# A change to a kernel

A Trainium2 kernel in raw Bass. Each change is traced through the code before it is run; then its result is given, and at the end why.

## The inputs

From the reference program:

~~~python
kernel_name = 'mk_flamingo_gated_d2_seqx_r8_8fa4c2'
~~~

The reference program's inputs, by name, type and shape:

~~~text
x: float32 [4, 256, 128]
ctx_1024: float32 [4, 1601, 128]
itok_BxSx64_0_2047: int32 [4, 256, 64]
g_xattn: float32 [2]
g_ffn: float32 [2]
L0_xattn_W_q: float32 [128, 128]
L0_xattn_W_kv_down: float32 [128, 128]
L0_xattn_W_kv_up: float32 [256, 128]
L0_xattn_W_out: float32 [128, 128]
L0_ffn_W1: float32 [128, 512]
L0_ffn_b1: float32 [512]
L0_ffn_quantum_phases: float32 [512]
L0_ffn_quantum_weights_real: float32 [512]
L0_ffn_quantum_weights_imag: float32 [512]
L0_ffn_W2: float32 [512, 128]
L0_ffn_b2: float32 [128]
L1_xattn_Wq: float32 [128, 1024]
L1_xattn_bq: float32 [1024]
L1_xattn_Wk: float32 [128, 1024]
L1_xattn_bk: float32 [1024]
L1_xattn_Wv: float32 [128, 1024]
L1_xattn_bv: float32 [1024]
L1_xattn_Wo: float32 [1024, 128]
L1_xattn_bo: float32 [128]
L1_xattn_ln_gamma: float32 [128]
L1_xattn_ln_beta: float32 [128]
L1_ffn_w_gate: int32 [384, 128]
L1_ffn_w_up: int32 [384, 128]
L1_ffn_w_down: int32 [128, 384]
~~~

## The kernel

This version passes the check below. Parts that the changes do not touch are left out, as marked.

~~~python
from contextlib import ExitStack
import numpy as np
import concourse.bass as bass
from concourse import mybir
F32 = mybir.dt.float32
F32R = mybir.dt.float32r
BF16 = mybir.dt.bfloat16
I32 = mybir.dt.int32
ALU = mybir.AluOpType
ACT = mybir.ActivationFunctionType
AX = mybir.AxisListType
P = 128
B, SQ, SKV = 4, 256, 1601
ROWS = B * SQ
NT = ROWS // P
QT = SQ // P
EPS = 1e-5
PI = float(np.pi)
H0, HD0, PICK, KEYS0 = 16, 8, 64, 256
KT0 = KEYS0 // P
PARTS = [range(0, 11), range(11, 22), range(22, 33), range(33, 44), range(44, 54), range(54, 64)]
NP = len(PARTS)
SCALE0 = HD0 ** -0.5
GROUPS = 4
GH = H0 // GROUPS
GW = GH * HD0
NEVER = -1e30
BLOCKS = -(-SKV // KEYS0)
H1, HD1 = 16, 64
PAIRS = H1 // 2
IT = B * PAIRS
SCALE1 = HD1 ** -0.5
NK = -(-SKV // P)
TK = SKV // NK
LASTK = SKV - (NK - 1) * TK
SPAD = SKV + 1
CHUNK = [(0, 402), (402, 400), (802, 400), (1202, 400)]
NC = len(CHUNK)
MAXAT = [(5, 1), (5, 2), (6, 0), (6, 1), (6, 2), (7, 0), (7, 1), (7, 2), (8, 0), (8, 1), (8, 2),
         (9, 0), (9, 1), (9, 2), (10, 0), (10, 1)]
VG = -(-NK // 4)
PACK = 3 * P + 2
PACKO = P + 1
F0, FC0 = 512, 4
F1, FC1 = 384, 3
MAGIC = 1.5 * 2.0 ** 23
TWO_PI_HI = 6.28125
TWO_PI_LO = 2 * np.pi - 6.28125
PI_DOWN = 3.1415925
def program(nc, x, ctxT, ctx0, idx, gates, wq4, wk4, select, wdT, wvT, woT, w1, b1, theta, wre, wim, w2, b2,
            wqkv, wout, bo, gamma, beta, wgT, wupT, wdnT, out):
    with ExitStack() as stack:
        def sb(name, shape, dt=F32):
            return stack.enter_context(nc.sbuf_tensor(name, shape, dt))
        def sem(name):
            return stack.enter_context(nc.semaphore(name))
        early = ExitStack()
        def eb(name, shape, dt=F32):
            return early.enter_context(nc.sbuf_tensor(name, shape, dt))
        X = sb("X", [P, NT, P])
        XN = sb("XN", [P, NT, P])
        XNT = sb("XNT", [P, ROWS])
# ... lines 63 to 79 left out
        Y = sb("Y", [P, NT, P])
# ... lines 81 to 87 left out
        QM = eb("QM", [P, 2, H0, P], F32R)
# ... lines 89 to 109 left out
        GC = eb("GC", [P, KEYS0])
        GCKV = eb("GCKV", [P, KEYS0])
# ... lines 112 to 120 left out
        AT = eb("AT", [P, FC0, ROWS])
# ... lines 122 to 125 left out
        KB = sb("KB", [P, 2, 2, SPAD], F32R)
        QB = sb("QB", [P, 2, 2, SQ], F32R)
        VH = sb("VH", [P, 2, NK, 2, P], F32R)
        VL = sb("VL", [P, 2, NK, 2, P], F32R)
        CT = sb("CT", [P, SPAD])
        WP = sb("WP", [P, 2, PACK])
        XB = sb("XB", [P, SQ])
        WO = sb("WO", [P, 2, PACKO])
        KA = sb("KA", [P, 2, 2, SPAD], F32R)
        QA = sb("QA", [P, 2, 2, SQ], F32R)
        PR = sb("PR", [P, 2, 2 * SQ])
        PH = sb("PH", [P, 2, 2 * SQ], F32R)
        PL = sb("PL", [P, 2, 2 * SQ], F32R)
# ... lines 139 to 144 left out
        ONR = sb("ONR", [P, SQ])
        ON = sb("ON", [P, SQ])
        PS = stack.enter_context(nc.psum_tensor("PS", [P, 8, 512], F32))
# ... lines 148 to 199 left out
        def outside(engine):
            engine.wait_ge(s_flag, 1)
            return engine.value_load(flag[0:1, 0:1], min_val=0, max_val=1)
        def all_blocks(engine, before, tile_start, block, tile_end, after=lambda: None):
            with engine.If(outside(engine) >= 1):
                before()
                with engine.Fori(0, B) as b:
                    with engine.Fori(0, QT) as q:
                        t = b * QT + q
                        tile_start(t)
                        with engine.Fori(0, BLOCKS) as j:
                            block(b, t, j, t * BLOCKS + j)
                        tile_end(t)
                after()
        def nothing(*_):
            pass
        ALLP = AT[:, :, :].rearrange("p f n -> p (f n)").rearrange("p (h k) -> p h k", k=KEYS0)
        JOBS = [("c", 0, 0), ("c", 0, 1), *[("k", g, n) for g in range(GROUPS) for n in range(2)],
                ("v", 0, 0), ("v", 0, 1), *[("q", g, n) for g in range(GROUPS) for n in range(2)]]
        def masked_q(engine, t, u):
            q = Q0[:, :, bass.ds(t * P, P)]
            return engine.tensor_tensor(
                QM[:, u, :, :].rearrange("p (g h) n -> p g h n", g=GROUPS),
                q.rearrange("p g (o n) -> p g o n", o=1).to_broadcast([P, GROUPS, GH, P]),
                sel[:, 0:GH].rearrange("p (a h o) -> p a h o", a=1, o=1)
                .to_broadcast([P, GROUPS, GH, P]), ALU.mult)
        def ln_vector(v, k, src, dst):
# ... lines 227 to 231 left out
            v.wait_ge(s_ln, 2 * NT * (k + 1))
            v.tensor_scalar(std[:, :], mv[:, :, 1], EPS, None, ALU.add).then_inc(s_var, 1)
            v.wait_ge(s_std, k + 1)
            v.reciprocal(rstd[:, :], std[:, :]).then_inc(s_rstd, 1)
# ... lines 236 to 239 left out
        def ln_scalar(a, k):
            a.wait_ge(s_var, k + 1)
            a.activation(std[:, :], std[:, :], ACT.Sqrt).then_inc(s_std, 1)
        def transpose_tensor(pe, k, ln):
            pe.wait_ge(s_xn, NT * (ln + 1))
            for n in range(2):
                if k:
                    pe.wait_ge(s_xnt, 2 * k)
                for t in range(4 * n, 4 * n + 4):
                    last = pe.transpose(PS[:, 6 + n, (t % 4) * P:(t % 4 + 1) * P], XN[:, t, :],
                                        ident[:, :])
                last.then_inc(s_tp, 1)
        def transpose_scalar(a, k):
            for n in range(2):
                a.wait_ge(s_tp, 2 * k + n + 1)
                a.activation(XNT[:, 512 * n:512 * (n + 1)], PS[:, 6 + n, :], ACT.Copy)\
                    .then_inc(s_xnt, 1)
# ... lines 257 to 279 left out
            def reload():
                sp.wait_ge(s_x0, NT)
                sp.dma_start(X[:, :, :], x.rearrange("(t p) d -> p t d", p=P)).then_inc(g_xl, 16)
            def load_block(b, t, j, n):
                sp.wait_ge(g_go, n + 1)
                sp.dma_start(GC[:, :], ctx0[b, :, bass.ds(j * KEYS0, KEYS0)]).then_inc(g_ctx, 16)
            all_blocks(sp, reload, nothing, load_block, nothing)
            def met():
                sp.wait_ge(s_xnt, 6)
            def load_batch(b):
                if b:
                    sp.dma_start(CT[:, :], ctxT[b]).then_inc(s_ct, 16)
                sp.dma_start(XB[:, :], XNT[:, bass.ds(b * SQ, SQ)]).then_inc(s_ct, 16)
                sp.wait_ge(s_ct, 32 * (b + 1))
            def load_pair(g, u):
                sp.dma_start(WP[:, u, :], wqkv[g]).then_inc(s_wp[u], 16)
            def load_out(g, u):
                sp.dma_start(WO[:, u, :], wout[g]).then_inc(s_wo[u], 16)
            def duplicate(s, u):
                for half, (k0, k1) in enumerate(((0, CHUNK[2][0]), (CHUNK[2][0], SPAD))):
                    sp.wait_ge(s_kh, NC * s + 2 * half + 2)
                    for h in range(2):
                        sp.dma_start(KA[HD1:P, u, h, k0:k1].bitcast(F32),
                                     KA[0:HD1, u, h, k0:k1].bitcast(F32)).then_inc(s_dup[u][half], 16)
                    if half == 0:
                        sp.dma_start(QB[0:HD1, u, :, :].bitcast(F32),
                                     QA[0:HD1, u, :, :].bitcast(F32)).then_inc(s_dup[u][half], 16)
# ... lines 307 to 382 left out
            def low_part(i, u, kt):
                n = NK * i + kt
                pool.wait_ge(s_pr, n + 1)
                if not (isinstance(n, int) and n < 2):
                    pool.wait_ge(s_pvl, n - 1)
                m = TK if kt < NK - 1 else LASTK
                c = (u + kt) % 2
                pool.tensor_tensor(PL[0:m, c, :], PR[0:m, c, :], PH[0:m, c, :].bitcast(F32),
                                   ALU.subtract).then_inc(s_pl, 1)
# ... lines 392 to 400 left out
        def _(pe):
            pe.wait_ge(s_w0, 16 * 7)
            for n, (what, g, half) in enumerate(JOBS):
# ... lines 404 to 407 left out
                if n >= 6:
# ... lines 409 to 411 left out
                    else:
                        pe.wait_ge(s_prol, n - 7 if last_what == "k" else n - 9)
                if n == 2:
                    pe.wait_ge(s_proe, 2)
                if what == "q" and g == half == 0:
                    pe.wait_ge(s_xnt, 2)
                if what == "v":
                    for t in range(4 * half, 4 * half + 4):
                        last = pe.matmul(PS[:, bank, (t % 4) * P:(t % 4 + 1) * P],
                                         CKV[:, t * P:(t + 1) * P], w0[:, 1, :], start=True, stop=True)
                else:
                    weights, source = {"c": (w0[:, 0, :], C0), "k": (wk[:, g, :], CKV),
                                       "q": (wq[:, g, :], XNT[:, :])}[what]
# ... lines 425 to 428 left out
            def count_part(t, part):
                pe.wait_ge(s_oh, NP * t + part + 1)
                if part == 0 and not (isinstance(t, int) and t == 0):
                    pe.wait_ge(s_nv, t)
                for k in PARTS[part]:
                    last = pe.matmul(PS[:, 6, 0:KEYS0], identb[:, :], onehot[:, k, :],
                                     start=(k == 0), stop=(k == PICK - 1))
                last.then_inc(s_cnt, 1)
            def scores0(t, b, u, hp):
                n = 8 * t + hp
                if hp == 0:
                    pe.wait_ge(s_qm, t + 1)
                if not (isinstance(n, int) and n < 2):
                    pe.wait_ge(s_t0, n - 1)
                for r in range(2):
                    last = pe.matmul(PS[:, hp % 2, r * KEYS0:(r + 1) * KEYS0],
                                     QM[:, u, 2 * hp + r, :],
                                     K0[:, (2 * hp + r) // GH, bass.ds(b * KEYS0, KEYS0)],
                                     start=True, stop=True)
                last.then_inc(s_s0, 1)
            def turn0(t, hp):
                n = 8 * t + hp
                pe.wait_ge(s_p0, n + 1)
                if not (isinstance(n, int) and n < 2):
                    pe.wait_ge(s_pts, n - 1)
                for r in range(2):
                    for kt in range(KT0):
                        c = (r * KT0 + kt) * P
                        last = pe.transpose(PS[:, 2 + hp % 2, c:c + P],
                                            P0[:, hp % 2, r, kt * P:(kt + 1) * P], ident[:, :])
                last.then_inc(s_pt, 1)
# ... lines 460 to 472 left out
            def turn_out0(t):
                pe.wait_ge(s_on0, 2 * t + 2)
                if not (isinstance(t, int) and t == 0):
                    pe.wait_ge(s_x0, t)
                pe.transpose(PS[:, 7, 0:P], O0[:, :, :].rearrange("p h e -> p (h e)"), ident[:, :])\
                    .then_inc(s_ot, 1)
            def project0(t):
                pe.wait_ge(s_ots, t + 1)
                pe.matmul(PS[:, 7, P:2 * P], O0T[:, :], w0[:, 2, :], start=True, stop=True)\
                    .then_inc(s_y0, 1)
            def attend0(t, u, batch, before=None, after=None):
                for hp in range(8):
                    if hp < 7:
                        scores0(t, batch, u, hp + 1)
                    elif after is not None:
                        scores0(t + 1, after, 1 - u, 0)
                    if after is not None and hp < NP:
                        count_part(t + 1, hp)
                    if hp:
                        turn0(t, hp)
                        out0(t, batch, hp - 1)
                    else:
                        if before is not None:
                            out0(t - 1, before, 7)
                        turn0(t, hp)
                    if before is not None and hp == 1:
                        turn_out0(t - 1)
                    if before is not None and hp == 2:
                        project0(t - 1)
            for part in range(NP):
                count_part(0, part)
            pe.wait_ge(s_range, 1)
# ... lines 505 to 558 left out
            def project(t):
                pe.wait_ge(g_norm, t + 1)
                pe.transpose(PS[:, 7, 0:P], O0[:, :, :].rearrange("p h e -> p (h e)"), ident[:, :])\
                    .then_inc(g_ot, 1)
                pe.wait_ge(g_ots, t + 1)
                pe.matmul(PS[:, 7, P:2 * P], O0T[:, :], w0[:, 2, :], start=True, stop=True)\
                    .then_inc(g_y, 1)
# ... lines 566 to 569 left out
            def second(n):
                f, half = n // 2, n % 2
                pe.wait_ge(s_act, n + 1)
                for t in range(4 * half, 4 * half + 4):
                    last = pe.matmul(PS[:, 2 + half, (t % 4) * P:(t % 4 + 1) * P],
                                     AT[:, f, t * P:(t + 1) * P], W2[:, f, :],
                                     start=(f == 0 and t % 4 == 0), stop=(f == FC0 - 1),
                                     skip_group_check=True)
                if f == FC0 - 1:
                    last.then_inc(s_fy, 1)
# ... lines 580 to 590 left out
            MAXB, SCB, OB, PJ = (0, 1), (2, 3), (4, 5), (6, 7)
            def side(s, u):
                def later(i):
                    return not (isinstance(i, int) and i <= 0)
                def q():
                    pe.wait_ge(s_wp[u], 16 * (s // 2 + 1) if isinstance(s, int) else
                               8 * (s - u) + 16)
                    if later(s):
                        pe.wait_ge(s_vl, VG * s - 1)
                    pe.matmul(PS[:, PJ[0], 0:SQ], WP[:, u, 0:P], XB[:, :], start=True, stop=True)\
                        .then_inc(s_qp, 1)
                def k(c):
                    def go():
                        if c == 0:
                            if later(s):
                                pe.wait_ge(s_vl, VG * s)
                        elif c == 1:
                            pe.wait_ge(s_ql, s + 1)
                            pe.wait_ge(s_qh, s + 1)
                        else:
                            pe.wait_ge(s_kl, NC * s + c - 1)
                        k0, n = CHUNK[c]
                        pe.matmul(PS[:, PJ[1 - c % 2], 0:n], WP[:, u, P:2 * P], CT[:, k0:k0 + n],
                                  start=True, stop=True).then_inc(s_kp, 1)
                    return go
                def v(g):
                    def go():
                        if g == 0:
                            pe.wait_ge(s_kl, NC * s + NC)
                        elif g == 1:
                            if not (isinstance(s, int) and s < 2):
                                pe.wait_ge(s_ya, s - 1)
                        else:
                            pe.wait_ge(s_vl, VG * s + g - 1)
                        for kt in range(4 * g, min(4 * g + 4, NK)):
                            m = TK if kt < NK - 1 else LASTK
                            last = pe.matmul(PS[0:m, PJ[g % 2], (kt % 4) * P:(kt % 4 + 1) * P],
                                             CT[:, kt * TK:kt * TK + m], WP[:, u, 2 * P:3 * P],
# ... lines 629 to 631 left out
                def m(n):
                    def go():
# ... lines 634 to 638 left out
                        if n in (0, 8):
                            each = 32 if n else 48
                            pe.wait_ge(s_dup[u][n // 8], each * (s // 2 + 1) if isinstance(s, int)
                                       else each // 2 * (s - u) + each)
                        if n >= 2 or later(s):
                            pe.wait_ge(s_mr, 16 * s + n - 1)
# ... lines 645 to 648 left out
                def rows():
                    pe.wait_ge(s_nl, s + 1)
                    for n in range(2 * QT):
                        last = pe.transpose(PS[0:2, MAXB[0], n * P:(n + 1) * P], negsplit[:, n, :],
                                            ident[:, :])
                    last.then_inc(s_nt, 1)
                return q, k, v, m, rows
            def scores(i, u, kt):
# ... lines 657 to 660 left out
                if not (isinstance(n, int) and n < 2):
                    pe.wait_ge(s_pr, n - 1)
                m = TK if kt < NK - 1 else LASTK
                bank = SCB[(u + kt) % 2]
                for h in range(2):
# ... lines 666 to 670 left out
            def values_high(i, u, kt, h):
                if h == 0:
# ... lines 673 to 675 left out
                    if kt == 0 and not (isinstance(i, int) and i < 2):
                        pe.wait_ge(s_nr, i - 1)
                m = TK if kt < NK - 1 else LASTK
                o = PS[:, OB[u], h * SQ:(h + 1) * SQ]
                p = PH[0:m, (u + kt) % 2, h * SQ:(h + 1) * SQ]
# ... lines 681 to 686 left out
            def values_low(i, u, kt):
                pe.wait_ge(s_pl, NK * i + kt + 1)
                m = TK if kt < NK - 1 else LASTK
                for h in range(2):
                    last = pe.matmul(PS[:, OB[u], h * SQ:(h + 1) * SQ], VH[0:m, u, kt, h, :],
                                     PL[0:m, (u + kt) % 2, h * SQ:(h + 1) * SQ], start=False,
                                     stop=(kt == NK - 1), skip_group_check=True)
                last.then_inc(s_pvl, 1)
            def project_pair(i, u):
                pe.wait_ge(s_wo[u], 16 * (i // 2 + 1) if isinstance(i, int) else 8 * (i - u) + 16)
                pe.wait_ge(s_bv, i + 1)
                if isinstance(i, int) and i >= IT - 2:
                    pe.wait_ge(s_vl, VG * IT)
                    pe.wait_ge(s_ya, i)
                else:
                    pe.wait_ge(s_kl, NC * i + 2 * NC + 3)
                for qt in range(QT):
                    last = pe.matmul(PS[:, PJ[1], qt * P:(qt + 1) * P], ON[:, qt * P:(qt + 1) * P],
                                     WO[:, u, 0:P], start=True, stop=True)
                last.then_inc(s_po, 1)
            def step(i, u, first=False, last=False):
                after = {(n, place): [] for n in range(NK) for place in range(3)}
                if not last:
# ... lines 710 to 717 left out
                    after[NK - 2, 2].append(rows)
                    after[NK - 1, 2].append(lambda: scores(i + 1, 1 - u, 0))
                if not first:
                    after[6, 0].insert(0, lambda: project_pair(i - 1, 1 - u))
                for kt in range(NK):
                    if kt + 1 < NK:
# ... lines 724 to 746 left out
            scores(0, 0, 0)
            step(0, 0, first=True)
            with pe.Fori(0, IT // 2 - 1) as j:
                step(2 * j + 1, 1)
# ... lines 751 to 756 left out
            def down(n):
                c, half = n // 2, n % 2
                pe.wait_ge(s_ht, n + 1)
                for t in range(4 * half, 4 * half + 4):
                    last = pe.matmul(PS[:, 4 + half, (t % 4) * P:(t % 4 + 1) * P],
                                     AT[:, c, t * P:(t + 1) * P],
                                     wf[:, 2 * F1 + c * P:2 * F1 + (c + 1) * P],
                                     start=(c == 0 and t % 4 == 0), stop=(c == FC1 - 1),
                                     skip_group_check=True)
                if c == FC1 - 1:
                    last.then_inc(s_fy, 1)
# ... lines 768 to 774 left out
                          XNT[:, 512 * half:512 * half + 512], start=True, stop=True).then_inc(s_g, 1)
                if n >= 2:
                    down(n - 2)
            for n in range(2 * FC1 - 2, 2 * FC1):
                down(n)
        @block.scalar
        def _(a):
            a.wait_ge(s_gate, 16)
            a.activation(gate[:, :], graw[:, :], ACT.Tanh).then_inc(s_tanh, 1)
            for n, (what, g, half) in enumerate(JOBS):
                if n == 6:
                    ln_scalar(a, 0)
                    transpose_scalar(a, 0)
                a.wait_ge(s_pro, n + 1)
                cols = slice(512 * half, 512 * half + 512)
                dst = {"c": CKV[:, cols], "k": K0[:, g, cols], "q": Q0[:, g, cols].bitcast(F32R),
                       "v": V0[:, :, :].rearrange("p t n -> p (t n)")[:, cols]}[what]
                a.activation(dst, PS[:, n % 6, :], ACT.Copy).then_inc(s_proe, 1)
            def log_counts(t):
                a.wait_ge(s_c1, t + 1)
                a.activation(logc[:, :], count1[:, :], ACT.Ln).then_inc(s_log, 1)
            def exps0(t, u, hp):
                n = 8 * t + hp
                a.wait_ge(s_nb, n + 1)
                if not (isinstance(n, int) and n < 2):
                    a.wait_ge(s_pt, n - 1)
                if hp == 0 and not (isinstance(t, int) and t < 2):
                    a.wait_ge(s_rec, 2 * t - 2)
                for r in range(2):
                    h = 2 * hp + r
                    last = a.activation(P0[:, hp % 2, r, :], T0[:, hp % 2, r, :], ACT.Exp,
                                        bias=nb0[:, h:h + 1], accum_out=sum0[:, u, h:h + 1])
                last.then_inc(s_p0, 1)
            def store0(t, hp):
                n = 8 * t + hp
                a.wait_ge(s_pt, n + 1)
                if not (isinstance(n, int) and n < 2):
                    a.wait_ge(s_o0, n - 1)
                a.activation(P0T[:, hp % 2, :, :, :].rearrange("p r k n -> p (r k n)"),
                             PS[:, 2 + hp % 2, :], ACT.Copy).then_inc(s_pts, 1)
            def store_out0(t):
                a.wait_ge(s_ot, t + 1)
                a.activation(O0T[:, :], PS[:, 7, 0:P], ACT.Copy).then_inc(s_ots, 1)
            def attend0(t, u, first=False, last=False):
                for hp in range(8):
                    if hp == NP and not last:
                        log_counts(t + 1)
                    if hp < 7:
                        exps0(t, u, hp + 1)
                    elif not last:
                        exps0(t + 1, 1 - u, 0)
                    store0(t, hp)
                    if hp == 1 and not first:
                        store_out0(t - 1)
            a.preload_act_table_set("natural_log_exp_and_others")
            log_counts(0)
            exps0(0, 0, 0)
            attend0(0, 0, first=True)
            with a.Fori(0, NT // 2 - 1) as j:
                attend0(2 * j + 1, 1)
                attend0(2 * j + 2, 0)
            attend0(NT - 1, 1, last=True)
            store_out0(NT - 1)
            def block(b, t, j, n):
                a.wait_ge(g_ckv, n + 1)
                a.activation(GCKV[:, :], PS[:, 0, 0:KEYS0], ACT.Copy).then_inc(g_ckvs, 1)
                a.wait_ge(g_kv, n + 1)
                for half in range(2):
                    a.activation(K0[:, 2 * half:2 * half + 2, 0:KEYS0],
                                 PS[:, 2 + half, :].rearrange("p (g k) -> p g k", g=2), ACT.Copy)
                a.activation(V0[:, 0:KT0, :].rearrange("p t n -> p (t n)"), PS[:, 1, 0:KEYS0],
                             ACT.Copy).then_inc(g_kvs, 1)
                a.wait_ge(g_c1, n + 1)
                a.activation(logc[:, :], count1[:, :], ACT.Ln).then_inc(g_log, 1)
                a.wait_ge(g_best, n + 1)
                a.activation(gshrink[:, 1, :], gshrink[:, 0, :], ACT.Exp).then_inc(g_shr, 1)
                for h in range(H0):
                    last = a.activation(ALLP[:, h, :], ALLP[:, h, :], ACT.Exp, bias=gneg[:, h:h + 1],
                                        accum_out=gpart[:, h:h + 1])
                last.then_inc(g_p, 1)
                for hp in range(8):
                    a.wait_ge(g_pt, 8 * n + hp + 1)
                    if hp:
                        a.wait_ge(g_o, 8 * n + hp)
                    a.activation(P0T[:, 0, :, :, :].rearrange("p r k n -> p (r k n)"), PS[:, 1, :],
                                 ACT.Copy).then_inc(g_pts, 1)
            def turned(t):
                a.wait_ge(g_ot, t + 1)
                a.activation(O0T[:, :], PS[:, 7, 0:P], ACT.Copy).then_inc(g_ots, 1)
            all_blocks(a, nothing, nothing, block, turned)
            ln_scalar(a, 1)
            a.wait_ge(s_th, 2)
            a.activation(trig[:, 4:6, :], trig[:, 2:4, :], ACT.Sin).then_inc(s_ths, 1)
            transpose_scalar(a, 1)
            a.wait_ge(s_th, 3)
            for n in range(10):
                if n < 8:
# ... lines 872 to 890 left out
            def side(s, u):
                def q():
                    a.wait_ge(s_qp, s + 1)
                    for h in range(2):
                        last = a.activation(QA[0:HD1, u, h, :], PS[HD1 * h:HD1 * h + HD1, 6, 0:SQ],
                                            ACT.Identity,
                                            bias=WP[HD1 * h:HD1 * h + HD1, u, 3 * P:3 * P + 1])
                    last.then_inc(s_qh, 1)
                def k(c):
                    def go():
                        a.wait_ge(s_kp, NC * s + c + 1)
                        k0, n = CHUNK[c]
                        for h in range(2):
                            last = a.activation(KA[0:HD1, u, h, k0:k0 + n],
                                                PS[HD1 * h:HD1 * h + HD1, 7 - c % 2, 0:n],
                                                ACT.Identity,
                                                bias=WP[HD1 * h:HD1 * h + HD1, u, 3 * P + 1:3 * P + 2])
                        last.then_inc(s_kh, 1)
                    return go
                def v(g):
                    def go():
                        a.wait_ge(s_vp, VG * s + g + 1)
                        k0, k1 = 4 * g, min(4 * g + 4, NK)
                        m = TK if k1 < NK else LASTK
                        a.activation(VH[0:m, u, k0:k1, :, 0:HD1],
                                     PS[0:m, 6 + g % 2, 0:(k1 - k0) * P]
                                     .rearrange("p (k h d) -> p k h d", h=2, d=HD1), ACT.Copy)\
                            .then_inc(s_vs, 1)
                    return go
                return q, k, v
            def exps(i, u, kt):
                n = NK * i + kt
                a.wait_ge(s_sc, n + 1)
                if not (isinstance(n, int) and n < 2):
                    a.wait_ge(s_pv, n - 1)
                    a.wait_ge(s_pl, n - 1)
                m = TK if kt < NK - 1 else LASTK
                c = (u + kt) % 2
                a.activation(PH[0:m, c, :], PS[0:m, 2 + c, :], ACT.Exp, scale=SCALE1).then_inc(s_ph, 1)
                a.activation(PR[0:m, c, :], PS[0:m, 2 + c, :], ACT.Exp, scale=SCALE1).then_inc(s_pr, 1)
            def add_bv(i, u):
                a.wait_ge(s_nr, i + 1)
                a.wait_ge(s_wo[u], 16 * (i // 2 + 1) if isinstance(i, int) else 8 * (i - u) + 16)
                if not (isinstance(i, int) and i == 0):
                    a.wait_ge(s_po, i)
                a.activation(ON[:, :], ONR[:, :], ACT.Identity, bias=WO[:, u, P:P + 1])\
                    .then_inc(s_bv, 1)
            def step(i, u, first=False, last=False):
                pieces = {n: [] for n in range(NK + 1)}
                if not last:
# ... lines 941 to 944 left out
                    for g in range(VG):
                        pieces[9 + g] = [v(g)]
                if not first:
                    pieces[5].append(lambda: add_bv(i - 1, 1 - u))
                for kt in range(NK):
                    exps(i, u, kt)
# ... lines 951 to 956 left out
            for g in range(VG):
                v(g)()
            step(0, 0, first=True)
            with a.Fori(0, IT // 2 - 1) as j:
                step(2 * j + 1, 1)
# ... lines 962 to 973 left out
        def _(v):
            v.wait_ge(s_iota, 1)
            v.tensor_copy(iota[:, :], iota_i[:, :]).then_inc(s_idxf, 1)
            v.wait_ge(s_idx, 16)
            v.tensor_copy(idxf[:, :, :], idxi[:, :, :]).then_inc(s_idxf, 1)
            v.wait_ge(s_x, 16)
            ln_vector(v, 0, X, XN)
            v.wait_ge(s_idxf, 2)
            v.tensor_reduce(flags[:, 0:1], idxf[:, :, :], AX.XY, ALU.max)
            v.tensor_reduce(flags[:, 1:2], idxf[:, :, :], AX.XY, ALU.min).then_inc(g_step, 1)
            v.wait_ge(g_step, 1)
            v.tensor_scalar(flags[:, 3:4], flags[:, 1:2], -1.0, KEYS0 - 1.0, ALU.mult, ALU.add)\
                .then_inc(g_step, 1)
            v.wait_ge(g_step, 2)
            v.tensor_tensor(flags[:, 2:3], flags[:, 0:1], flags[:, 3:4], ALU.max).then_inc(s_range, 1)
            v.wait_ge(s_w0, 16 * 7)
            for n, (what, g, half) in enumerate(JOBS):
                if what in "kq":
                    v.wait_ge(s_proe, n + 1)
                    cols = slice(512 * half, 512 * half + 512)
                    which, dst = (GH, K0[:, g, cols]) if what == "k" else \
                        (GH + 1, Q0[:, g, cols].bitcast(F32R))
                    v.scalar_tensor_tensor(dst, dst.bitcast(F32), sel[:, which:which + 1],
                                           PS[:, n % 6, :], ALU.mult, ALU.add).then_inc(s_prol, 1)
            def picks(t, part):
                if not (isinstance(t, int) and t == 0):
                    v.wait_ge(s_cnt, NP * t - NP + 1 + part)
                for k in PARTS[part]:
                    last = v.tensor_scalar(onehot[:, k, :], iota[:, :], idxf[:, t, k:k + 1]
                                           if isinstance(t, int) else
                                           idxf[:, bass.ds(t, 1), k:k + 1].rearrange("p o n -> p (o n)"),
                                           None, ALU.is_equal)
                last.then_inc(s_oh, 1)
            def read_counts(t):
                v.wait_ge(s_cnt, NP * t + NP)
                if not (isinstance(t, int) and t == 0):
                    v.wait_ge(s_mask, t)
                v.tensor_scalar(count1[:, :], PS[:, 6, 0:KEYS0], 1.0, None, ALU.max).then_inc(s_c1, 1)
                v.tensor_scalar(never[:, :], PS[:, 6, 0:KEYS0], 0.5, NEVER, ALU.is_lt, ALU.mult)\
                    .then_inc(s_nv, 1)
            def make_mask(t, u):
                v.wait_ge(s_log, t + 1)
                v.wait_ge(s_nv, t + 1)
                v.scalar_tensor_tensor(mask[:, u, :], logc[:, :], 1.0 / SCALE0, never[:, :],
                                       ALU.mult, ALU.add).then_inc(s_mask, 1)
            def max0(t, u, hp, more):
                n = 8 * t + hp
                if hp == 0:
                    v.wait_ge(s_mask, t + 1)
                v.wait_ge(s_s0, n + 1)
                if not (isinstance(n, int) and n < 2):
                    v.wait_ge(s_p0, n - 1)
                if more and hp < NP:
                    picks(t + 1, hp)
                if more and hp == NP:
                    read_counts(t + 1)
                if more and hp == NP + 1:
                    make_mask(t + 1, 1 - u)
                for r in range(2):
                    last = v.tensor_tensor_reduce(T0[:, hp % 2, r, :],
                                                  PS[:, hp % 2, r * KEYS0:(r + 1) * KEYS0],
                                                  mask[:, u, :], SCALE0, -3e38, ALU.add, ALU.max,
                                                  mx0[:, 2 * hp + r:2 * hp + r + 1])
                last.then_inc(s_t0, 1)
                v.wait_ge(s_t0, n + 1)
                v.tensor_scalar(nb0[:, 2 * hp:2 * hp + 2], mx0[:, 2 * hp:2 * hp + 2], -1.0, None,
                                ALU.mult).then_inc(s_nb, 1)
            def norm0(t, u, half):
                v.wait_ge(s_p0, 8 * t + 4 * half + 4)
                v.reciprocal(rec0[:, 8 * half:8 * half + 8], sum0[:, u, 8 * half:8 * half + 8])\
                    .then_inc(s_rec, 1)
                v.wait_ge(s_rec, 2 * t + half + 1)
                v.wait_ge(s_o0, 8 * t + 4 * half + 4)
                if half == 0 and not (isinstance(t, int) and t == 0):
                    v.wait_ge(s_ot, t)
                own = PS[:, 4:6, :].rearrange("p b n -> p (b n)")
                own = bass.AP(own.tensor, own.offset + 64 * half, [own.ap[0], [P + HD0, 8], [1, HD0]])
                v.tensor_tensor(O0[:, 8 * half:8 * half + 8, :], own,
                                rec0[:, 8 * half:8 * half + 8].rearrange("p (h o) -> p h o", o=1)
                                .to_broadcast([P, 8, HD0]), ALU.mult).then_inc(s_on0, 1)
            def add0(t):
                v.wait_ge(s_y0, t + 1)
                xt = X[:, bass.ds(t, 1), :].rearrange("p o n -> p (o n)")
                v.scalar_tensor_tensor(xt, PS[:, 7, P:2 * P], gate[:, 0:1], xt, ALU.mult, ALU.add)\
                    .then_inc(s_x0, 1)
            def attend0(t, u, first=False, last=False):
                for hp in range(8):
                    max0(t, u, hp, not last)
                    if hp == 0 and not first:
                        norm0(t - 1, 1 - u, 1)
                    if hp == 3 and not first:
                        add0(t - 1)
                    if hp == 5:
                        norm0(t, u, 0)
            for part in range(NP):
                picks(0, part)
            read_counts(0)
            make_mask(0, 0)
            v.wait_ge(s_rrow, 1)
            v.tensor_reduce(flagrow[0:1, 0:1], PS[0:1, 7, 0:P], AX.X, ALU.max).then_inc(g_step, 1)
            v.wait_ge(g_step, 3)
            v.tensor_scalar(flagrow[0:1, 1:2], flagrow[0:1, 0:1], KEYS0 - 0.5, None, ALU.is_gt)\
                .then_inc(g_step, 1)
            v.wait_ge(g_step, 4)
            v.tensor_copy(flag[0:1, 0:1], flagrow[0:1, 1:2]).then_inc(s_flag, 1)
            v.wait_ge(s_tanh, 1)
            attend0(0, 0, first=True)
            with v.Fori(0, NT // 2 - 1) as j:
                attend0(2 * j + 1, 1)
                attend0(2 * j + 2, 0)
            attend0(NT - 1, 1, last=True)
            norm0(NT - 1, 1, 1)
            add0(NT - 1)
            SO_FAR = 7
            TILE_STEPS, BLOCK_STEPS, END_STEPS = 3, 10, 1
            PER_TILE = TILE_STEPS + BLOCKS * BLOCK_STEPS + END_STEPS
            def done(ins, count):
                ins.then_inc(g_step, 1)
                v.wait_ge(g_step, count)
            def true_picks():
                done(v.tensor_scalar(away[:, :, :], idxf[:, :, :], 0.0, float(SKV), ALU.is_lt,
                                     ALU.mult), 5)
                done(v.tensor_tensor(idxf[:, :, :], idxf[:, :, :], away[:, :, :], ALU.add), 6)
                done(v.tensor_scalar(idxf[:, :, :], idxf[:, :, :], SKV - 1.0, 0.0, ALU.min,
                                     ALU.max), 7)
                v.wait_ge(g_xl, 16)
            def tile_start(t):
                masked_q(v, t, 0).then_inc(g_qm, 1)
                v.tensor_scalar(gbest[:, 1, :], mx0[:, :], 0.0, -3e38, ALU.mult, ALU.add)
                v.memset(gsum[:, :], 0.0).then_inc(g_step, 1)
                v.memset(gacc[:, :, :], 0.0).then_inc(g_step, 1)
                v.tensor_scalar(gidx[:, :], idxf[:, bass.ds(t, 1), :].rearrange("p o k -> p (o k)"),
                                float(KEYS0), None, ALU.add).then_inc(g_step, 1)
            def block(b, t, j, n):
                base = t * PER_TILE + SO_FAR + TILE_STEPS + j * BLOCK_STEPS
                v.wait_ge(g_step, base)
                v.tensor_scalar(gidx[:, :], gidx[:, :], float(KEYS0), None, ALU.subtract)\
                    .then_inc(g_go, 1)
                v.wait_ge(g_go, n + 1)
                for k in range(PICK):
                    last = v.tensor_scalar(onehot[:, k, :], iota[:, :], gidx[:, k:k + 1], None,
                                           ALU.is_equal)
                last.then_inc(g_oh, 1)
# ... lines 1117 to 1124 left out
                v.wait_ge(g_cnt, n + 1)
                v.tensor_scalar(count1[:, :], PS[:, 6, 0:KEYS0], 1.0, None, ALU.max).then_inc(g_c1, 1)
                v.tensor_scalar(never[:, :], PS[:, 6, 0:KEYS0], 0.5, NEVER, ALU.is_lt, ALU.mult)\
                    .then_inc(g_nv, 1)
# ... lines 1129 to 1139 left out
                v.wait_ge(g_t, 8 * n + 8)
                done(v.tensor_scalar(ALLP[:, :, :], ALLP[:, :, :], SCALE0, None, ALU.mult), base + 1)
                done(v.tensor_reduce(mx0[:, :], ALLP[:, :, :], AX.X, ALU.max), base + 2)
                done(v.tensor_tensor(gbest[:, 0, :], mx0[:, :], gbest[:, 1, :], ALU.max), base + 3)
                v.tensor_scalar(gneg[:, :], gbest[:, 0, :], -1.0, None, ALU.mult).then_inc(g_step, 1)
                done(v.tensor_tensor(gshrink[:, 0, :], gbest[:, 1, :], gbest[:, 0, :], ALU.subtract),
                     base + 5)
# ... lines 1147 to 1164 left out
            def tile_end(t):
                base = t * PER_TILE + SO_FAR + PER_TILE
                v.wait_ge(g_step, base - 1)
                done(v.reciprocal(rec0[:, :], gsum[:, :]), base)
                v.tensor_tensor(O0[:, :, :], gacc[:, :, :],
                                rec0[:, :].rearrange("p (h o) -> p h o", o=1)
                                .to_broadcast([P, H0, HD0]), ALU.mult).then_inc(g_norm, 1)
                v.wait_ge(g_y, t + 1)
                xt = X[:, bass.ds(t, 1), :].rearrange("p o n -> p (o n)")
                v.scalar_tensor_tensor(xt, PS[:, 7, P:2 * P], gate[:, 0:1], xt, ALU.mult, ALU.add)\
                    .then_inc(g_x, 1)
            v.wait_ge(s_x0, NT)
            all_blocks(v, true_picks, tile_start, block, tile_end, lambda: v.wait_ge(g_x, NT))
            ln_vector(v, 1, X, XN)
            v.wait_ge(s_ff, 16 * 7)
            links = []
            def chain(ins):
                links.append(1)
                ins.then_inc(s_dv2, 1)
                v.wait_ge(s_dv2, len(links))
            def reduce_angle(dst, src, tmp):
                chain(v.tensor_scalar(tmp, src, 1 / (2 * PI), MAGIC, ALU.mult, ALU.add))
                chain(v.tensor_scalar(tmp, tmp, MAGIC, None, ALU.subtract))
                chain(v.scalar_tensor_tensor(dst, tmp, -TWO_PI_HI, src, ALU.mult, ALU.add))
                chain(v.scalar_tensor_tensor(dst, tmp, -TWO_PI_LO, dst, ALU.mult, ALU.add))
            reduce_angle(trig[:, 1, :], fcol[:, 1, :], trig[:, 0, :])
            chain(v.tensor_scalar(trig[:, 3, :], trig[:, 1, :], PI / 2, None, ALU.add))
            chain(v.tensor_scalar(trig[:, 0, :], trig[:, 3, :], PI, -2 * PI, ALU.is_gt, ALU.mult))
            chain(v.tensor_tensor(trig[:, 3, :], trig[:, 3, :], trig[:, 0, :], ALU.add))
# ... lines 1194 to 1203 left out
            chain(v.tensor_tensor(trig[:, 0, :], trig[:, 0, :], fcol[:, 3, :], ALU.mult))
            chain(v.tensor_scalar(trig[:, 6, :], trig[:, 0, :], 0.1, None, ALU.mult))
            for n in range(9):
                if n < 8:
                    v.wait_ge(s_hid, 2 * n + 2)
                    arg, tmp = ff[:, n % 3, 1, :], ff[:, n % 3, 4, :]
                    chain(v.tensor_scalar(tmp, arg, 1 / (2 * PI), MAGIC, ALU.mult, ALU.add))
                    chain(v.tensor_scalar(tmp, tmp, MAGIC, None, ALU.subtract))
                    chain(v.scalar_tensor_tensor(arg, tmp, -TWO_PI_HI, arg, ALU.mult, ALU.add))
                    v.scalar_tensor_tensor(arg, tmp, -TWO_PI_LO, arg, ALU.mult, ALU.add)\
# ... lines 1214 to 1221 left out
            v.wait_ge(s_wi, 16 * 3)
            v.tensor_scalar(wf[:, :], wi[:, :], 1.0 / 127.0, None, ALU.mult).then_inc(s_wf, 1)
            def add_ffn(n, g, bias, base):
                y = PS[:, base + n % 2, :].rearrange("p (t d) -> p t d", d=P)
                v.wait_ge(s_fy, n + 1)
                if bias:
                    v.tensor_tensor(yb[:, n, :, :], y, B2[:, :].rearrange("p (o d) -> p o d", o=1)
                                    .to_broadcast([P, 4, P]), ALU.add).then_inc(s_yb, 1)
                    v.wait_ge(s_yb, n + 1)
                    y = yb[:, n, :, :]
                xs = X[:, 4 * (n % 2):4 * (n % 2) + 4, :]
                v.scalar_tensor_tensor(xs, y, gate[:, g:g + 1], xs, ALU.mult, ALU.add)\
                    .then_inc(s_x0, 4)
# ... lines 1235 to 1244 left out
            def side(s, u):
                def q():
                    v.wait_ge(s_qh, s + 1)
                    for h in range(2):
                        last = v.scalar_tensor_tensor(
                            QA[HD1:P, u, h, :], PS[HD1 * h:HD1 * h + HD1, 6, 0:SQ],
                            WP[HD1 * h:HD1 * h + HD1, u, 3 * P:3 * P + 1],
                            QA[0:HD1, u, h, :].bitcast(F32), ALU.add, ALU.subtract)
                    last.then_inc(s_ql, 1)
                def k(c):
                    def go():
                        v.wait_ge(s_kh, NC * s + c + 1)
                        k0, n = CHUNK[c]
                        for h in range(2):
                            last = v.scalar_tensor_tensor(
                                KB[0:HD1, u, h, k0:k0 + n], PS[HD1 * h:HD1 * h + HD1, 7 - c % 2, 0:n],
                                WP[HD1 * h:HD1 * h + HD1, u, 3 * P + 1:3 * P + 2],
                                KA[0:HD1, u, h, k0:k0 + n].bitcast(F32), ALU.add, ALU.subtract)
                        last.then_inc(s_kl, 1)
                    return go
                def low(g):
                    def go():
                        v.wait_ge(s_vs, VG * s + g + 1)
                        k0, k1 = 4 * g, min(4 * g + 4, NK)
                        n = TK if k1 < NK else LASTK
                        v.tensor_tensor(VL[0:n, u, k0:k1, :, 0:HD1],
                                        PS[0:n, 6 + g % 2, 0:(k1 - k0) * P]
                                        .rearrange("p (k h d) -> p k h d", h=2, d=HD1),
                                        VH[0:n, u, k0:k1, :, 0:HD1].bitcast(F32), ALU.subtract)\
                            .then_inc(s_vl, 1)
                    return go
                def m(n):
                    def go():
                        if n == 0 and not (isinstance(s, int) and s == 0):
                            v.wait_ge(s_nm, s)
                        v.wait_ge(s_ms, 16 * s + n + 1)
                        cols = CHUNK[n // NC][1]
                        v.tensor_reduce(negpart[:, n % NC, n // NC:n // NC + 1],
                                        PS[:, n % 2, 0:cols], AX.X, ALU.max, negate=True)\
                            .then_inc(s_mr, 1)
                    return go
                def split():
                    v.wait_ge(s_mr, 16 * s + 16)
                    if not (isinstance(s, int) and s == 0):
                        v.wait_ge(s_nl, s)
                        v.wait_ge(s_nt, s)
                    v.tensor_reduce(negmax[:, :], negpart[:, :, :], AX.X, ALU.min).then_inc(s_nm, 1)
                    v.wait_ge(s_nm, s + 1)
                    v.tensor_copy(neghi[:, :], negmax[:, :]).then_inc(s_nh, 1)
                    v.wait_ge(s_nh, s + 1)
                    v.tensor_copy(negsplit[:, :, 0], neghi[:, :].bitcast(F32))
                    v.tensor_tensor(negsplit[:, :, 1], negmax[:, :], neghi[:, :].bitcast(F32),
                                    ALU.subtract).then_inc(s_nl, 1)
                def store():
                    v.wait_ge(s_nt, s + 1)
                    for h in range(2):
                        last = v.tensor_copy(QB[HD1:HD1 + 2, u, h, :], PS[0:2, 0, h * SQ:(h + 1) * SQ])
                    last.then_inc(s_nq, 1)
                return q, k, low, m, split, store
            def copy_sums(i, u):
                v.wait_ge(s_pvl, NK * i + NK)
                if not (isinstance(i, int) and i == 0):
                    v.wait_ge(s_rc, i)
                for h in range(2):
                    last = v.tensor_copy(sums[HD1 * (1 - h):HD1 * (2 - h), :],
                                         PS[HD1:P, 4 + u, h * SQ:(h + 1) * SQ])
                last.then_inc(s_su, 1)
            def recip_sums(i, u):
                v.wait_ge(s_su, i + 1)
                if not (isinstance(i, int) and i == 0):
                    v.wait_ge(s_nr, i)
                v.reciprocal(recip[:, :], sums[:, :]).then_inc(s_rc, 1)
            def normalise(i, u):
                v.wait_ge(s_rc, i + 1)
                if not (isinstance(i, int) and i == 0):
                    v.wait_ge(s_bv, i)
                for h in range(2):
                    last = v.tensor_tensor(ONR[HD1 * h:HD1 * h + HD1, :],
                                           PS[0:HD1, 4 + u, h * SQ:(h + 1) * SQ],
                                           recip[HD1 * (1 - h):HD1 * (2 - h), :], ALU.mult)
                last.then_inc(s_nr, 1)
            def add_pair(i, b):
                v.wait_ge(s_po, i + 1)
                if not (isinstance(i, int) and i == 0):
                    v.wait_ge(s_ya, i)
                y = Y[:, bass.ds(b * QT, QT), :].rearrange("p t d -> p (t d)")
                v.tensor_tensor(y, y, PS[:, 7, 0:QT * P], ALU.add).then_inc(s_ya, 1)
            def step(i, u, b_prev, first=False, last=False):
                pieces = {n: [] for n in range(NK + 1)}
                if not last:
# ... lines 1335 to 1343 left out
                    pieces[NK - 1].insert(0, store)
                if not first:
                    pieces[0].insert(0, lambda: copy_sums(i - 1, 1 - u))
                    pieces[0].insert(2, lambda: recip_sums(i - 1, 1 - u))
                    pieces[4].insert(0, lambda: normalise(i - 1, 1 - u))
                    pieces[6].insert(1, lambda: add_pair(i - 1, b_prev))
                for kt in range(NK + 1):
                    for piece in pieces[kt]:
# ... lines 1352 to 1361 left out
            store()
            step(0, 0, 0, first=True)
            with v.Fori(0, B - 1) as b:
                with v.Fori(0, PAIRS // 2) as j:
# ... lines 1366 to 1394 left out
def kernel(**inputs):
# ... lines 1396 to 1400 left out
    ctxT = g["ctx_1024"].transpose(0, 2, 1)
    pair = lambda w: w.reshape(P, PAIRS, P).transpose(1, 0, 2)
    cols = lambda v: v.reshape(PAIRS, P, 1)
    four = lambda w: _np.tile(w.reshape(P, GROUPS, 1, GW), (1, 1, P // GW, 1)).reshape(P, GROUPS, P)
    row = _np.arange(P)
# ... lines 1406 to 1432 left out
    args = [nc.dram_tensor(f"in_{k}", a.shape, _mybir.dt.from_np(a.dtype), kind="ExternalInput").ap()
            for k, a in arrays.items()]
    out = nc.dram_tensor("out_0", (ROWS, P), F32, kind="ExternalOutput").ap()
# ... lines 1436 to 1439 left out
~~~

## The check

Each version is built for the chip and then run in the instruction-level simulator with its race detector on. The run must end, and the outputs must be finite and agree with the reference within bounds. A version can fail by a data race, a semaphore race, a deadlock, NaN or inf, wrong values, a read of memory that it has not written, or a refusal by the build. The simulator fills memory that was never written with NaN and refuses most reads of bytes that still belong to an earlier tile.

## Change 1, to the kernel above

~~~diff
--- before.py
+++ after.py
@@ -817,12 +817,12 @@
                 a.activation(O0T[:, :], PS[:, 7, 0:P], ACT.Copy).then_inc(s_ots, 1)
             def attend0(t, u, first=False, last=False):
                 for hp in range(8):
-                    if hp == NP and not last:
-                        log_counts(t + 1)
                     if hp < 7:
                         exps0(t, u, hp + 1)
                     elif not last:
                         exps0(t + 1, 1 - u, 0)
+                    if hp == NP - 1 and not last:
+                        log_counts(t + 1)
                     store0(t, hp)
                     if hp == 1 and not first:
                         store_out0(t - 1)
@@ -1016,7 +1016,7 @@
                 v.wait_ge(s_nv, t + 1)
                 v.scalar_tensor_tensor(mask[:, u, :], logc[:, :], 1.0 / SCALE0, never[:, :],
                                        ALU.mult, ALU.add).then_inc(s_mask, 1)
-            def max0(t, u, hp, more):
+            def max0(t, u, hp, more, between=None):
                 n = 8 * t + hp
                 if hp == 0:
                     v.wait_ge(s_mask, t + 1)
@@ -1029,6 +1029,8 @@
                     read_counts(t + 1)
                 if more and hp == NP + 1:
                     make_mask(t + 1, 1 - u)
+                if between is not None:
+                    between()
                 for r in range(2):
                     last = v.tensor_tensor_reduce(T0[:, hp % 2, r, :],
                                                   PS[:, hp % 2, r * KEYS0:(r + 1) * KEYS0],
@@ -1058,9 +1060,10 @@
                     .then_inc(s_x0, 1)
             def attend0(t, u, first=False, last=False):
                 for hp in range(8):
-                    max0(t, u, hp, not last)
-                    if hp == 0 and not first:
-                        norm0(t - 1, 1 - u, 1)
+                    if hp == 1 and not first:
+                        max0(t, u, hp, not last, lambda: norm0(t - 1, 1 - u, 1))
+                    else:
+                        max0(t, u, hp, not last)
                     if hp == 3 and not first:
                         add0(t - 1)
                     if hp == 5:
~~~

### Trace

**Step 1. The hunks.**
- Scalar `attend0`: `log_counts(t + 1)` moves from the head of trip `hp == 6` (NP = 6, ahead of `exps0(t, u, 7)`) to trip `hp == 5`, between `exps0(t, u, 6)` and `store0(t, 5)`. It touches `count1`, `logc`, `s_c1`, `s_log`.
- Vector `max0`: a new argument `between` is called after the waits and the `picks`/`read_counts`/`make_mask` branches, before the two reduces.
- Vector `attend0`: `norm0(t - 1, 1 - u, 1)` moves from after `max0(t, 0)` into `max0(t, 1)`. It touches `rec0`, `sum0`, `O0`, PSUM banks 4 and 5, `s_p0`, `s_rec`, `s_o0`, `s_on0`.

**Step 2. Can scalar block on `s_c1` at its new place?**
`log_counts(t+1)` waits `s_c1 >= t+2`. Its new predecessor `exps0(t, u, 6)` waits `s_nb >= 8t+7`, raised at the end of `max0(t, 6)`. Inside that same `max0`, `if more and hp == NP: read_counts(t + 1)` raises `s_c1` before the reduces. For t = 0, `s_nb >= 7` therefore follows the second `s_c1` in vector's program, so `s_c1 >= 2` cannot depend on anything scalar has yet to issue.

What does `max0(t, 6)` itself need? It needs `s_s0 >= 8t+7`, `s_p0 >= 8t+5` and `s_cnt >= 6(t+1)+6`. Tensor issues `scores0(t, 6)` and `count_part(t+1, 5)` in its trip hp = 5, both before `turn0(t, 5)`. `scores0` needs `s_t0 >= 8t+5`, and `count_part` needs `s_oh >= 6(t+1)+6`, from `picks(t+1, 5)` in `max0(t, 5)`. None needs `store0(t, 5)`. The old order also ran `exps0(6)` before `store0(5)`, so this dependence already existed. No new cycle arises here.

**Step 3. Does the earlier Ln overwrite `logc` or read `count1` too soon?**
The previous `logc` is read by `make_mask(t)`. `read_counts(t+1)` does `v.wait_ge(s_mask, t)` with its argument t+1, so it waits for `s_mask >= t+1`, which is `make_mask(t)` complete. Only then is `s_c1` raised to t+2. Scalar's wait carries that order, so the overwrite follows the read, and `count1` is written before Ln reads it. `make_mask(t+1)` in `max0(t, 7)` still waits `s_log >= t+2`, and scalar now supplies it earlier. Last tile: `not last` suppresses the log, and vector's `more` is False, so the counts pair up.

**Step 4. Can the moved `norm0` deadlock?**
For t = 1, vector is in `max0(1, 1)`, n = 9. It waits `s_s0 >= 10`, then `s_p0 >= 8`, does `picks(2, 1)`, then `norm0(0, 0, 1)`: `s_p0 >= 8`, reciprocal, `s_rec >= 2`, `s_o0 >= 8`.
- `s_s0 >= 10` comes from `scores0(1, 1)`, first in tensor's trip hp = 0 of tile 1. It needs `s_t0 >= 8`, raised by `max0(0, 7)`.
- Next on tensor is `count_part(2, 0)`. It needs `s_oh >= 13` from `picks(2, 0)` in `max0(1, 0)`, and `s_nv >= 2`. Both are already issued by vector.
- Next is `out0(0, 7)`, whose body is left out. The eighth `s_o0` evidently comes from it, and its printed partner is `store0(0, 7)`. Scalar runs that after `exps0(1, 1, 0)`, needing `s_nb >= 9` from `max0(1, 0)`, already past.

Does `store0(0, 7)` need anything behind `norm0`? It needs `s_pt >= 8` and `s_o0 >= 6`, both from tile 0's tensor trips. So `s_o0 >= 8` is reachable while vector sits in `between`.

The middle trip t = 4 has the same shape: `s_s0 >= 34`, `s_p0 >= 32`, `s_rec >= 8`, `s_o0 >= 32`. At t = 7 the `count_part` and `picks` calls are absent, which only removes waits.

**Step 5. Who needs `norm0`'s increments, and are they now too late?**
- Scalar: `exps0(t, u, 0)` waits `s_rec >= 2t-2` for t >= 2. For t = 2 that is 2, supplied in `max0(1, 1)`, long before `exps0(2, ..., 0)` at the end of tile 1.
- Tensor: `turn_out0(t-1)` waits `s_on0 >= 2t` in trip hp = 1 after `turn0(t, 1)` and `out0(t, 0)`. `turn0(t, 1)` needs `s_p0 >= 8t+2`, which needs `s_nb >= 8t+2`, now raised after `norm0`. Does `norm0` in turn need `turn0(t, 1)`? Its last need is `out0(t-1, 7)`, earlier on tensor. No cycle.
- `picks(t+1, 1)` precedes `between`, so `count_part(t+1, 1)` does not wait on it.
- `add0(t-1)` at hp = 3 needs `s_y0 >= t`, from `project0(t-1)` in tensor's hp = 2, after scalar's `store_out0` at hp = 1. Still in order.

**Step 6. Bytes and banks during the moved `norm0`.**
Could tensor write banks 4 and 5 for tile t while `norm0(t-1, ., 1)` reads them? `out0(t, 0)` stands after `turn0(t, 1)`, which waits `s_p0 >= 8t+2`, then scalar's `s_nb >= 8t+2`. Vector raises that after the sequence `norm0`, two reduces, a `s_t0 >= 8t+2` wait and the negation. The Trainium skill states that VectorE is strict FIFO, with the next op held by the pipeline drain, and the reduces follow the `norm0` read. An additional `s_on0` wait in `out0` is in unseen lines; the later position of `out0(t, 0)` relative to `norm0` is supported by the printed chain.

Bank 1 is read by the reduces of `max0(t, 1)` after `norm0`. Tensor's next writer of it, `scores0(t, 3)`, waits `s_t0 >= 8t+2`, so the delay is safe.

`sum0[:, 1-u]` is read under `s_p0 >= 8t`. Its next writer, `exps0(t+1, 1-u, 0)`, waits `s_rec >= 2t`, raised by exactly this reciprocal.

**Step 7. `O0`, `rec0` and semaphore order.**
`O0[:, 8:16]` for tile t-1: the previous reader `turn_out0(t-2)` is ordered by the half-0 call, which waits `s_ot >= t-1` at hp = 5 of tile t-1 and precedes this one on vector. The next half-0 write, `norm0(t, u, 0)` at hp = 5, waits `s_ot >= t`. `s_rec` and `s_on0` still increment in the sequence half 0, half 1 of each tile, so their counts keep their meaning. The explicit `v.wait_ge(s_rec, 2 * t + half + 1)` stays between the reciprocal and its reader, and moves with the block. The last tile's `norm0(NT - 1, 1, 1)` after the loop is untouched.

**Step 8. Builder side.**
The lambda is called at once, with the same `t` and `u`. On `first`, hp = 1 takes the `else` arm, so no tile -1 is named. With a loop expression for t, half = 1 skips the `isinstance` branch. Operands are unchanged in shape and engine.

**Step 9. Weighing.**
No printed line yields a cycle, an unordered access or a changed value. The riskiest access is the delayed read of banks 4 and 5, closed by `pe.wait_ge(s_p0, n + 1)` in `turn0(t, 1)` ahead of `out0(t, 0)`. The riskiest wait is `s_o0 >= 8t` inside `max0(t, 1)`, satisfied by work placed earlier on tensor and scalar. The residual doubt is the hidden body of `out0`. The forecast is that the version should pass.

Verdict before the run: it passes the check (chance of passing: 91 in 100).

### Result

The version passed the check.

## Why change 1 passed

A near version deadlocked:

~~~text
DeadlockException: Deadlock detected!
simulate(): machine quiescent with 40 timeline(s) still parked — deadlock:
  core 0 I-1168: parked on SemWait { wait: SyncWait { sync_type: semaphore, id: 135, ant_name: Some("l0_probsT_stored"), wait_mode: sem_ge_imm, wait_value: Some(1), wait_reg: None }, receive_overhead_ns: 29 }
  core 0 I-133: parked on SemWait { wait: SyncWait { sync_type: semaphore, id: 115, ant_name: Some("xn_ready"), wait_mode: sem_ge_imm, wait_value: Some(16), wait_reg: None }, receive_overhead_ns: 0 }
  core 0 I-3640: parked on SemWait { wait: SyncWait { sync_type: semaphore, id: 132, ant_name: Some("l0_negmax"), wait_mode: sem_ge_imm, 
~~~

From that version to this one:

~~~diff
--- before.py
+++ after.py
@@ -820,8 +820,8 @@
                     if hp < 7:
                         exps0(t, u, hp + 1)
+                    elif not last:
+                        exps0(t + 1, 1 - u, 0)
                     if hp == NP - 1 and not last:
                         log_counts(t + 1)
-                    elif not last:
-                        exps0(t + 1, 1 - u, 0)
                     store0(t, hp)
                     if hp == 1 and not first:
~~~

The scalar queue could most easily have broken where `log_counts` was moved next to the `if`/`elif` pair. In this version `elif not last:` belongs to `if hp < 7:`, so `exps0(t + 1, 1 - u, 0)` is issued only at hp = 7, after seven `store0` calls of tile t.

In the near version the `elif` hung on `if hp == NP - 1 and not last:`. At t = 0, hp = 0 scalar then issued `exps0(1, 1, 0)` ahead of `store0(0, 0)`. It waits `s_nb >= 9`, which only `max0(1, 0)` raises. Without the store, tensor stops on `s_pts >= 1`, likely in `out0(0, 0)`, whose body is left out; the printed `turn0(0, 2)` needs the same value. In that case tensor never reaches `scores0(0, 3)`, so `max0(0, 3)` waits on `s_s0 >= 4` and `s_nb` stays at 3. Even without that stop, `max0(0, 4)` needs `s_p0 >= 3` from `exps0(0, 0, 2)`, which scalar has not issued.

The message fits: `l0_probsT_stored` with `wait_value: Some(1)`, likely tensor, and `l0_negmax`, likely scalar; that value is cut off. The rule comes from the code: each queue issues its waits in written order, and scalar must store before it waits on later vector work that needs that store.

The `log_counts` move holds because `read_counts(t + 1)` precedes the reduces in `max0(t, 6)`. The moved `norm0` holds because `out0(t - 1, 7)` stands at hp = 0 on tensor, before anything that needs `max0(t, 1)` complete.

The trace in hindsight. The forecast was right. Steps 2 and 4 decided it: `s_c1` is raised in `max0(t, 6)` before its reduces, and `s_o0 >= 8t` can be met while vector stands in `max0(t, 1)`. Step 6 overstates the skill: its VectorE page says that a next op which is not held starts earlier, so the drain is no general hold. The in-order queue and the `s_t0` wait remain to carry that step. Step 4 used the right pairing, `store0(0, 7)` after `exps0(1, 1, 0)`, but no step asked which `if` the `elif` belongs to, the point where the near version fell. Steps 4 and 6 rest on the left-out `out0` for `s_o0` and for the writes to banks 4 and 5; the pass settles that doubt for the simulator only. Timing on a chip is not run.

To carry over. When a guarded call is moved near an `if`/`elif` pair in a queue's loop, check which `if` the `elif` now follows, and run the first trip to see whether a wait on later work has moved ahead of the increment that work needs.
